# A change to a kernel

A Trainium2 kernel in raw Bass. Each change is traced through the code before it is run; then its result is given, and at the end why.

## The inputs

From the reference program:

~~~python
kernel_name = 'mk_xattn_ffn_d1_seqx_r4_ca4cc9'
~~~

The reference program's inputs, by name, type and shape:

~~~text
x: float32 [2, 512, 256]
ctx_1024: float32 [2, 1024, 256]
L0_xattn_W_Q: float32 [256, 256]
L0_xattn_b_Q: float32 [256]
L0_xattn_W_K: float32 [256, 256]
L0_xattn_b_K: float32 [256]
L0_xattn_W_V: float32 [256, 256]
L0_xattn_b_V: float32 [256]
L0_xattn_W_O: float32 [256, 256]
L0_xattn_b_O: float32 [256]
L0_ffn_router_w: float32 [8, 256]
L0_ffn_router_bias: float32 [8]
L0_ffn_sw1: float32 [256, 512]
L0_ffn_sw3: float32 [256, 512]
L0_ffn_sw2: float32 [512, 256]
L0_ffn_ew1: float32 [8, 256, 256]
L0_ffn_ew2: float32 [8, 256, 256]
~~~

## The kernel

This version passes the check below. Parts that the changes do not touch are left out, as marked.

~~~python
from contextlib import ExitStack
import concourse.bass as bass
from concourse import mybir
# ... lines 4 to 9 stand in the diff
P = 128
B, S, T, D = 2, 512, 1024, 256
NH, DK = 16, 16
NE, HS = 8, 512
HT = HS // P
N = 512
KT = D // P
GH = 4
NG = B * NH // GH
HG = NH // GH
QT = S // P
KP = T // P // 2
UG = GH * KP
# ... lines 23 to 26 left out
HP = P // 2
RSTEP = HP // DK
BIAS_ROW = TERMS
ZERO_ROW = BIAS_ROW + 2 * RSTEP
DVE_ENDS = 6
WARM = 16
EPS = 1e-5
# ... lines 34 to 41 stand in the diff
    jobs += [("K", 0, 1, 0), ("K", 0, 1, 1), ("Q", 0, 1, 0)]
    jobs += [("V", 0, i, 0) for i in range(4)] + [("T", 1, 0, 0), ("T", 1, 1, 0)]
# ... lines 44 to 50 left out
        return sum(1 for n in range(upto) if n % 4 == i)
    def around_unit(n):
        todo = []
# ... lines 54 to 88 left out
        if r == 14:
            todo += [("xpose2", 0)]
        if 17 <= r <= 20:
# ... lines 92 to 97 stand in the diff
    steps += [("job", 4), ("mid", 4), ("split", 4), ("job", 5), ("mid", 5), ("stats", 1), ("rstd", 1)]
    steps += [("job", 6), ("mid", 6), ("job", 7), ("mid", 7), ("norm1", 1), ("job", 8), ("job", 9)]
# ... lines 100 to 109 left out
    steps.append(("clear",))
    for n in range(NU + 6):
# ... lines 112 to 154 stand in the diff
            ring_at[("h", st[1])] = len(ring_at)
    tile_at = {}
    for st in steps:
        if st[0] == "unit":
            for i in range(2):
                tile_at[("score", st[1], i)] = len(tile_at)
        if st[0] == "negmax" and st[1] or st[0] == "sums" and st[1] < DVE_ENDS:
            tile_at[st] = len(tile_at)
# ... lines 163 to 176 stand in the diff
    def chunk_src(c):
# ... lines 178 to 181 left out
    with ExitStack() as ctx:
        def sb(name, shape, dt):
            return ctx.enter_context(nc.sbuf_tensor(name, shape, dt))
        def sem(name):
            return ctx.enter_context(nc.semaphore(name))
        psum = ctx.enter_context(nc.psum_tensor("psum", [P, 8, N], F32))
# ... lines 188 to 201 stand in the diff
        parts = [SWH[:, c, :].rearrange("p (i n) -> p i n", i=2) for c in range(PARTS_RING)]
# ... lines 203 to 208 left out
        ident = sb("ident", [P, P], F32)
        identb = sb("identb", [P, P], BF16)
        identr = sb("identr", [P, P], F32R)
        selr = sb("selr", [P, P], F32R)
        sel = sb("sel", [P, P], F32)
# ... lines 214 to 224 left out
        comb = sb("comb", [P, 8, NE], F32)
        one_rows = sb("one_rows", [P, 4], F32)
        one_col = sb("one_col", [P, 1], F32)
        exp_in = sb("exp_in", [P, 1], F32)
# ... lines 229 to 232 left out
        xn = sb("xn", [P, 8, D], F32)
# ... lines 234 to 242 left out
        U = [TMP[:, 0, :], TMP[:, 1, :]]
# ... lines 244 to 253 stand in the diff
        ld_w = [sem(f"ld_w{w}") for w in range(3)]
# ... lines 255 to 267 left out
        xn_ready = sem("xn_ready")
# ... lines 269 to 274 left out
        jobs_done = sem("jobs_done")
# ... lines 276 to 282 left out
        bias_loaded = [sem(f"bias_loaded{i}") for i in range(2)]
        ring_full = sem("ring_full")
        ring_empty = [sem(f"ring_empty{i}") for i in range(2)]
        negm_ready = sem("negm_ready")
        scores_done = sem("scores_done")
        exp_done = sem("exp_done")
        pv_done = sem("pv_done")
# ... lines 290 to 294 left out
        w_split = sem("w_split")
# ... lines 296 to 308 left out
        h_free = [sem(f"h_free{i}") for i in range(2)]
# ... lines 310 to 317 stand in the diff
        def slot_empty(st):
            return ring_empty[ring_at[st] % 2]
        def freed(st):
            return ring_empty[ring_at[st] % 2], ring_at[st] // 2 + 1
        def h_bank(p, i):
# ... lines 323 to 328 stand in the diff
        def _(sp):
            xt = x.rearrange("(b p t) d -> p b t d", b=B, p=P)
            sp.dma_start(x_sb[:, 0:4, :], xt[:, 0]).then_inc(ld_x[0], 16)
            sp.dma_start(wraw[:, WK], wkT).then_inc(ld_w[WK], 16)
            sp.dma_start(PB[:, 0, :], ctxT[0]).then_inc(ld_ctx[0], 16)
# ... lines 334 to 375 left out
                    sp.wait_ge(exp_done, tile_at[("negmax", g)] + 1)
# ... lines 377 to 385 left out
            def load_chunk(c):
                if c == 0:
                    for done in kq_stored[-PARTS_RING:]:
                        sp.wait_ge(done, 16)
                if c >= 2:
                    sp.wait_ge(w_split, c - 1)
                dst = RAW[:, c % 2, :]
                if c >= 4:
                    dst = dst.rearrange("p (k n) -> p k n", k=2)
                sp.dma_start(dst, chunk_src(c)).then_inc(wraw_loaded[c % 2], 16)
# ... lines 396 to 411 left out
            def sums_in(g):
                sp.wait_ge(su_split, g + 1)
                if g:
                    done = ("sums", g - 1)
# ... lines 416 to 444 stand in the diff
            pool.memset(mhalf[:, :], -0.5).then_inc(const_step, 1)
# ... lines 446 to 449 left out
            for k in range(4):
                pool.affine_select(out=one_rows[:, k:k + 1], in_=one_rows[:, k:k + 1], compare_op=ALU.not_equal,
                                   fill=1.0, base=-(HP * (k // 2) + BIAS_ROW + RSTEP * (k % 2)), pattern=[[0, 1]],
# ... lines 453 to 496 left out
                    pool.wait_ge(scores_done, tile_at[("negmax", g - 2)] + 1)
# ... lines 498 to 511 left out
            pool.wait_ge(xn_ready, 8)
            pool.wait_ge(ld_rows, 16)
            for t in range(8):
                pool.tensor_tensor(x_sb[:, t, :], x_sb[:, t, :], bo_sb[:, :], ALU.add).then_inc(bo_added, 1)
            def split_chunk(c):
                pool.wait_ge(wraw_loaded[c % 2], 16 * (c // 2 + 1))
# ... lines 518 to 530 stand in the diff
                pool.tensor_tensor(lo, RAW[:, c % 2, :], raw(hi), ALU.subtract).then_inc(w_split, 1)
            def split_reciprocals(g):
# ... lines 533 to 535 left out
                pool.tensor_scalar(rsum_hl[:, 0], rsum16[:, :], 1.0, 1.0, ALU.mult, ALU.mult).then_inc(pool_chain, 1)
                splits_done[0] += 1
# ... lines 538 to 543 stand in the diff
                        split_chunk(c)
                if g >= 2:
                    pool.wait_ge(exp_done, tile_at[("sums", g - 2)] + 1)
                    pool.tensor_tensor(RC, U[g % 2], RC, ALU.mult).then_inc(rc_scaled, 1)
# ... lines 548 to 554 left out
                if g >= 2:
                    pool.wait_ge(a_hi, g - 1)
                    pool.tensor_tensor(ao[(g - 2) % HG][1], RC, raw(ao[(g - 2) % HG][0]), ALU.subtract)\
# ... lines 558 to 567 stand in the diff
                it = splits[i]
                if it[0] == "w":
                    act.wait_ge(ld_w[it[1]], 16)
                    act.activation(w_hl[it[1]][0], wraw[:, it[1]], ACT.Copy).then_inc(split_hi, 1)
# ... lines 572 to 615 left out
            def hidden(p):
                tb, k = pairs[p]
                if p < 2:
                    act.wait_ge(ring_full, ring_at[("h", p)] + 1)
                else:
# ... lines 621 to 632 stand in the diff
            act.activation(KS[0][:, :, :].rearrange("p j t -> p (j t)"), one_col[:, 0:1].broadcast_to([P, GH * N]),
                           ACT.Copy).then_inc(ks_init, 1)
            for st in steps:
# ... lines 636 to 674 left out
                elif st[0] == "xpose2":
                    b = st[1]
                    act.wait_ge(ring_full, ring_at[st] + 1)
                    for i in range(2):
                        act.activation(xt_hl[0][:, i, b, :], ring_bank(st, i), ACT.Copy).then_inc(t2_hi, 1)
                elif st[0] == "router":
                    b = st[1]
                    act.wait_ge(rt_logits, b + 1)
                    act.activation(rt[b][:, 1], rt[b][:, 0], ACT.Exp, scale=-1.0)\
# ... lines 684 to 689 stand in the diff
            def link(ins):
                chain[0] += 1
                ins.then_inc(dve_chain, 1)
                dve.wait_ge(dve_chain, chain[0])
            def variances(b):
                ts = slice(4 * b, 4 * b + 4)
                for t in range(4 * b, 4 * b + 4):
                    last = dve.bn_aggr(mv[:, t, :], stats[:, t, :])
# ... lines 698 to 719 left out
            def job(n):
# ... lines 721 to 726 left out
                if kind in "KQ" and kq_of[jobs[n]] < PARTS_RING:
                    c = kq_of[jobs[n]]
                    dve.wait_ge(kq_hi, c + 1)
                    hi, lo = parts[c][:, 0, :], parts[c][:, 1, :]
                    dve.scalar_tensor_tensor(out=lo, in0=bank[n % 4][:, :], scalar=kq_bias(kind, m), in1=raw(hi),
                                             op0=ALU.add, op1=ALU.subtract).then_inc(job_free[n % 4], 1)
            def route(st):
# ... lines 734 to 736 left out
                dst = comb[:, ts, :]
# ... lines 738 to 743 stand in the diff
                dve.wait_ge(rt_logits, b + 1)
                dve.tensor_copy(rs[:, 0, 0:1], lg[:, 0, 0:1]).then_inc(slot_empty(st), 1)
                dve.wait_ge(rt_exp, b + 1)
                bc = lambda v: v.broadcast_to([P, 4, NE])
                col = lambda i: rs[:, i, ts].rearrange("p (t o) -> p t o", o=1)
# ... lines 749 to 753 left out
                def first_max(oh):
# ... lines 755 to 758 left out
                    link(dve.tensor_tensor(oh, w_, bc(col(1)), ALU.is_equal))
# ... lines 760 to 765 stand in the diff
                link(dve.tensor_scalar(col(5), col(4), 1e-9, None, ALU.is_gt))
# ... lines 767 to 771 left out
                link(dve.tensor_tensor(both, both, bc(col(7)), ALU.mult))
# ... lines 773 to 812 stand in the diff
                g, r = m // UG, m % UG
                if r == 0 and g >= 2:
                    dve.wait_ge(negm_ready, g - 1)
                ring_wait(("max", m))
# ... lines 817 to 826 left out
            for st in steps:
# ... lines 828 to 898 left out
                elif st[0] == "oproj":
# ... lines 900 to 902 left out
                    for i in range(2):
                        t = 4 * b + 2 * i
                        dst = x_sb[:, t:t + 2, :]
                        src = ring_bank(st, i).rearrange("p (t n) -> p t n", t=2)
                        last = dve.tensor_tensor(dst, src, dst, ALU.add)
# ... lines 908 to 915 stand in the diff
                for i, (u, v) in enumerate(((0, 0), (0, 1), (1, 0))):
                    r = pe.matmul(dst, a_hl[u], b_hl[v], start=first and i == 0, stop=last and i == 2)
                return r
            def job(n):
                kind, b, m, tb = jobs[n]
# ... lines 921 to 942 left out
                else:
                    pe.wait_ge(w_lo, 3)
                    pe.wait_ge(ctx_lo[b], 1 if m < 2 else 2)
                    for t in range(2):
                        c0 = (2 * m + t) % 4 * P
                        for kt in range(KT):
                            r = product(o[:, t * D:(t + 1) * D], [c[2 * b + m // 2][:, kt, c0:c0 + P] for c in ctx_hl],
                                        [w[:, kt, :] for w in w_hl[WV]], kt == 0, kt == KT - 1)
# ... lines 951 to 960 stand in the diff
                if ring_at[st] >= 2:
                    pe.wait_ge(slot_empty(st), ring_at[st] // 2)
# ... lines 963 to 975 left out
            def maxima(m, half):
# ... lines 977 to 979 left out
                return pe.matmul(ring_bank(("max", m), half), QS[s][rows, j, qt * P:(qt + 1) * P],
# ... lines 981 to 986 stand in the diff
                pe.matmul(bank[3], identb[:, :], RU[:, :].bitcast(BF16)[:, 0:N], start=True, stop=True)
            for st in steps:
# ... lines 989 to 1082 left out
                elif st[0] == "logits":
# ... lines 1084 to 1092 left out
                    if t == 3:
                        r.then_inc(ring_full, 1)
                elif st[0] == "h":
                    p = st[1]
# ... lines 1097 to 1111 stand in the diff
                    r.then_inc(h_full, 1)
                elif st[0] == "h_part":
                    p, i, kt = st[1:]
                    if (i, kt) == (0, 0):
# ... lines 1116 to 1118 left out
                        elif p == 2:
                            pe.wait_ge(exp_done, ALL_TILES)
                        else:
                            pe.wait_ge(u_ready, NG)
                    last = hidden_part(p, i, kt)
# ... lines 1124 to 1151 stand in the diff
    import concourse.bacc as _bacc
# ... lines 1153 to 1180 left out
    for name, v in data.items():
        v = _np.ascontiguousarray(v)
        arrays[f"in_{name}_dram"] = v
        args.append(nc.dram_tensor(f"in_{name}_dram", v.shape, _mybir.dt.from_np(v.dtype), kind="ExternalInput").ap())
    args.append(nc.dram_tensor("out_0_dram", (B * S, D), F32, kind="ExternalOutput").ap())
# ... lines 1186 to 1188 left out
~~~

## The check

Each version is built for the chip and then run in the instruction-level simulator with its race detector on. The run must end, and the outputs must be finite and agree with the reference within bounds. A version can fail by a data race, a semaphore race, a deadlock, NaN or inf, wrong values, a read of memory that it has not written, or a refusal by the build. The simulator fills memory that was never written with NaN and refuses most reads of bytes that still belong to an earlier tile.

## Change 1, to the kernel above

~~~diff
--- before.py
+++ after.py
@@ -4,6 +4,7 @@
 F32 = mybir.dt.float32
 F32R = mybir.dt.float32r
 BF16 = mybir.dt.bfloat16
+I32 = mybir.dt.int32
 ALU = mybir.AluOpType
 ACT = mybir.ActivationFunctionType
 AX = mybir.AxisListType
@@ -34,8 +35,12 @@
 PARTS_RING = 6
 SLOTS = 3
 PR = 8
-HR = 12
+NTL = 15
+XR = 8
+TR = 4
 EW = 8
+EXPERT = 2048
+SPARE = B * S
 def xattn_ffn(nc, x, ctxT, wqT, wkT, wvT, woP, smalls, bias_rows, sw1, sw3, sw2, ew1, ew2, out):
     splits = [("w", 0), ("c", 0, 0), ("c", 0, 1), ("w", 1), ("w", 2), ("c", 1, 0), ("c", 1, 1)]
     jobs = [("K", 0, 0, 0), ("T", 0, 0, 0), ("T", 0, 1, 0), ("K", 0, 0, 1), ("Q", 0, 0, 0)]
@@ -92,6 +97,8 @@
             todo += [("logits", 0, r - 17)]
         if r == 22:
             todo += [("router", 0)]
+        if r == 26:
+            todo += [("rank", 0), ("place", 0)]
         return todo
     steps = [("stats", 0), ("rstd", 0), ("split", 0), ("split", 1), ("norm1", 0), ("split", 2), ("split", 3)]
     steps += [("job", 0), ("job", 1), ("job", 2), ("mid", 0), ("mid", 1), ("mid", 2), ("job", 3), ("mid", 3)]
@@ -112,43 +119,48 @@
         if n < NU:
             steps.append(("unit", n, n + LEAD if n + LEAD < NU else None))
         steps += around_unit(n)
-    pairs = [(tb, k) for tb in range(2) for k in range(HT + NE)]
+    pairs = [(tb, k) for tb in range(2) for k in range(HT)]
     steps += [("h_part", i // 4, i % 4 // KT, i % KT) for i in range(8, 16)]
-    steps += [("h", 0), ("h", 1), ("oproj_part", 1), ("h", 2), ("h", 3)]
-    steps += [("sums", NG - 1), ("norm", NG - 1)]
-    for p in range(4, len(pairs)):
-        tb, k = pairs[p]
-        if p == 6:
-            steps += [("stats2", 1, t) for t in range(4)]
-        if p == 7:
-            steps += [("var2", 1)]
-        if p == 9:
+    steps += [("h", 0), ("h", 1), ("h", 2), ("h", 3), ("table", 0), ("index", 0), ("oproj_part", 1)]
+    steps += [("sums", NG - 1), ("norm", NG - 1), ("y", 0, 0), ("y", 0, 1), ("oproj", 1), ("y", 0, 2), ("y", 0, 3)]
+    def tile_steps(b, i):
+        return [(kind, NTL * b + i - d) for d, kind in enumerate(("tx", "th", "tt", "ty")) if 0 <= i - d < NTL]
+    for i in range(NTL + 3):
+        steps += tile_steps(0, i)
+        if i == 0:
+            steps += [("stats2", 1, t) for t in range(4)] + [("var2", 1)]
+        if i == 2:
             steps += [("norm2", 1)]
-        steps.append(("h", p))
-        if p == 4:
-            steps.append(("oproj", 1))
-        if p == 10:
+        if i == 3:
             steps += [("xpose2", 1)]
-        if p in (13, 14, 15):
-            steps += [("logits", 1, p - 13)]
-        if p == 15:
-            steps += [("logits", 1, 3), ("router", 1)]
-        if k == HT:
-            steps.append(("y", tb * (NE + 1)))
-        elif k > HT:
-            steps.append(("y", tb * (NE + 1) + k - HT))
-        elif k == 0:
-            steps.append(("y", tb * (NE + 1) - 1))
-    LAST_Y = 2 * (NE + 1) - 1
-    steps.append(("y", LAST_Y))
+        if i == 5:
+            steps += [("logits", 1, t) for t in range(4)]
+        if i == 6:
+            steps += [("router", 1)]
+        if i == 9:
+            steps += [("rank", 1)]
+        if i == 10:
+            steps += [("place", 1)]
+        if i == 16:
+            steps += [("table", 1), ("index", 1)]
+    steps += [("h", p) for p in range(4, 8)]
+    for i in range(NTL + 3):
+        steps += tile_steps(1, i)
+        if i == 4:
+            steps += [("combine", 0)]
+        if i >= NTL - 1:
+            steps += [("y", 1, i - NTL + 1)]
+    steps += [("combine", 1)]
     ring_at = {}
     for st in steps:
         if st[0] == "unit" and st[2] is not None:
             ring_at[("max", st[2])] = len(ring_at)
-        if st[0] in ("max", "oproj", "xpose2", "y") or st == ("negmax", 0):
+        if st[0] in ("max", "oproj", "xpose2", "rank", "table") or st == ("negmax", 0):
             ring_at[st] = len(ring_at)
         if st[0] == "sums" and st[1] >= DVE_ENDS:
             ring_at[st] = len(ring_at)
+        if st[0] == "y" and st[2] == 3:
+            ring_at[("y", st[1])] = len(ring_at)
         if st[0] == "logits" and st[2] == 0:
             ring_at[("router", st[1])] = len(ring_at)
         if st[0] == "h_part" and st[1] < 2 and st[2:] == (1, 1):
@@ -163,14 +175,8 @@
     ALL_TILES = len(tile_at)
     def tiles_upto(n):
         return tile_at[("score", n, 1)] + 1
-    def y_of_entry(i):
-        tb, k = i // (HT + 2 * NE), i % (HT + 2 * NE)
-        return tb * (NE + 1) + (0 if k < HT else 1 + (k - HT) // 2)
-    def entry_of_pair(p):
-        tb, k = pairs[p]
-        return tb * (HT + 2 * NE) + (k if k < HT else HT + 2 * (k - HT))
     NSW = 6
-    NCH = NSW + 2 * 2 * NE
+    NCH = NSW + 2 * NE
     sw_src = [sw1[0:P, :], sw1[P:D, :], sw3[0:P, :], sw3[P:D, :],
               sw2[0:2 * P, :].rearrange("(k p) n -> p k n", p=P), sw2[2 * P:, :].rearrange("(k p) n -> p k n", p=P)]
     EARLY = NSW + EW
@@ -188,14 +194,18 @@
         bank = [psum[:, i, :] for i in range(8)]
         acc = bank[3]
         x_sb = sb("x_sb", [P, 8, D], F32)
-        R1 = sb("R1", [P, 8, 1024], F32R)
+        EWT = sb("EWT", [P, 2 * NE, 1024], F32R)
+        R1 = EWT[:, 0:8, :]
         SWH = sb("SWH", [P, NSW, 1024], F32R)
         WH = sb("WH", [P, 10, N], F32R)
         XT = sb("XT", [P, 8, N], F32R)
         PB = sb("PB", [P, PR, 2 * N], F32)
         VA = sb("VA", [P, B, 8, NH, DK + 1], F32)
-        QS = [sb(f"QS{i}", [P, GH, S], F32R) for i in range(SLOTS)]
-        KS = [sb(f"KS{i}", [P, GH, T // 2], F32R) for i in range(SLOTS)]
+        S2 = sb("S2", [P, 4, 1024], F32R)
+        slots = [(EWT[:, 8 + 4 * i:10 + 4 * i, :], EWT[:, 10 + 4 * i:12 + 4 * i, :]) for i in range(2)]
+        slots.append((S2[:, 0:2, :], S2[:, 2:4, :]))
+        QS = [q.rearrange("p a b -> p (a b)").rearrange("p (j t) -> p j t", j=GH) for q, _ in slots]
+        KS = [k.rearrange("p a b -> p (a b)").rearrange("p (j t) -> p j t", j=GH) for _, k in slots]
         RAW = sb("RAW", [P, 2, N], F32)
         TMP = sb("TMP", [P, 3, N], F32)
         RU = sb("RU", [P, N], F32R)
@@ -244,10 +254,34 @@
         RC = TMP[:, 2, :]
         kq_sum = U
         ao = [[WH[:, 2 * i + u, :] for u in range(2)] for i in range(3)] + [[XT[:, 1, :], XT[:, 3, :]]]
-        hid = [[t[:, 2 * i + u, :] for u in range(2)] for s in (2, 0, 1) for t in (QS[s], KS[s]) for i in range(2)]
+        hid = [[t[:, 2 * i + u, :] for u in range(2)] for t in (QS[2], KS[2]) for i in range(2)]
+        EWf = EWT[:, :, :].rearrange("p a b -> p (a b)")
+        va = [VA[:, b].rearrange("p t h d -> p (t h d)") for b in range(B)]
+        xg = [va[0][:, i * D:(i + 1) * D] for i in range(XR)]
+        ys = [va[1][:, i * D:(i + 1) * D] for i in range(TR)]
+        hs = [va[1][:, (TR + i) * D:(TR + i + 1) * D] for i in range(TR)]
+        pbt = [WH[:, 2 * i:2 * i + 2, :].rearrange("p w (u k n) -> p w u k n", u=2, k=KT) for i in range(TR)]
+        yk = PB[:, 0:4, 0:N]
+        work = [xn[:, 4 * (1 - b):4 * (2 - b), :].rearrange("p a b -> p (a b)") for b in range(B)]
+        onehot = [w[:, 320:832].bitcast(BF16).rearrange("p (i n) -> p i n", i=8) for w in work]
+        token = [w[:, 832:952].bitcast(BF16).rearrange("p (i n) -> p i n", i=8) for w in work]
+        lower = sb("lower", [P, P], BF16)
+        ones = identb
+        before = sb("before", [P, NE, NE], F32)
+        steps128 = sb("steps128", [P, 4], F32)
+        spare = sb("spare", [P, NTL], F32)
+        lane = exp_in
+        column = sel
+        kept = va[0][:, XR * D:]
+        gk = kept[:, 0:16].rearrange("p (b k t) -> p b k t", b=B, k=2)
+        gidx, sidx, texp = (kept[:, 16 + 30 * i:46 + 30 * i].bitcast(I32).rearrange("p (b i) -> p b i", b=B)
+                            for i in range(3))
+        both_b = sb("both_b", [P, 4, NE], BF16)
         rt = [xn[:, 4 * (1 - b):4 * (2 - b), :].rearrange("p a b -> p (a b)")[:, 0:10 * 4 * NE]
               .rearrange("p (i t e) -> p i t e", i=10, e=NE) for b in range(B)]
         qs_d = nc.dram_tensor("qs_d", (B, 2, 2, DK, 2, GH, N), F32, kind="Internal").ap()
+        xn_d = [nc.dram_tensor(f"xn_d{b}", (S, D), F32, kind="Internal").ap() for b in range(B)]
+        ys_d = [nc.dram_tensor(f"ys_d{b}", (SPARE + NTL * P, D), F32, kind="Internal").ap() for b in range(B)]
         ks_d = nc.dram_tensor("ks_d", (B, 2, 2, 2, DK, 2, GH, N), F32, kind="Internal").ap()
         ld_x = [sem(f"ld_x{b}") for b in range(B)]
         ld_ctx = [sem(f"ld_ctx{i}") for i in range(3)]
@@ -310,8 +344,26 @@
         g_ready = sem("g_ready")
         ht_ready = sem("ht_ready")
         stored = sem("stored")
-        half_full = sem("half_full")
-        half_final = sem("half_final")
+        order_consts = sem("order_consts")
+        both_ready = sem("both_ready")
+        texp_ready = sem("texp_ready")
+        place_ready = sem("place_ready")
+        index_ready = sem("index_ready")
+        xn_stored = [sem(f"xn_stored{b}") for b in range(B)]
+        xg_loaded = [sem(f"xg_loaded{i}") for i in range(XR)]
+        ys_stored = [sem(f"ys_stored{i}") for i in range(TR)]
+        yk_loaded = [sem(f"yk_loaded{i}") for i in range(2)]
+        combined = sem("combined")
+        x_turned = sem("x_turned")
+        x_hi = sem("x_hi")
+        x_lo = sem("x_lo")
+        h_done = sem("h_done")
+        gelu_done = sem("gelu_done")
+        h_turned = sem("h_turned")
+        h_hi = sem("h_hi")
+        h_lo = sem("h_lo")
+        y_done = sem("y_done")
+        y_out = sem("y_out")
         block = ctx.enter_context(nc.Block())
         def ring_bank(st, i=0):
             return bank[4 + 2 * (ring_at[st] % 2) + i]
@@ -323,6 +375,10 @@
             return ring_bank(("h", p), i) if p < 2 else bank[2 * (p % 2) + i]
         def stack_count(g):
             return 16 * (3 * TERMS * (g // SLOTS + 1) + 2 * (g // SLOTS) + (2 if g % SLOTS else 0))
+        def turned(i):
+            return bank[i][:, 0:D].rearrange("p (k n) -> p k n", k=KT)
+        def ys_count(i, b):
+            return 16 * sum(1 for n in range(NTL * (b + 1)) if n % TR == i)
         def kq_bias(kind, m):
             return bqk[:, m:m + 1] if kind == "Q" else bqk[:, 2 + m:3 + m]
         @block.sync
@@ -416,29 +472,44 @@
                     sp.wait_ge(*((scores_done, tile_at[done] + 1) if done in tile_at else (ring_full, ring_at[done] + 1)))
                 for i in range(2):
                     sp.dma_start(raw(RU[DK + i::32, :]), raw(rsum_hl[:, i, :])).then_inc(ru_loaded, 16)
+            def store_xn(b):
+                sp.wait_ge(xn_ready, 12 + 4 * b)
+                sp.dma_start(xn_d[b].rearrange("(p t) d -> p t d", p=P), xn[:, 4 * b:4 * b + 4, :])\
+                    .then_inc(xn_stored[b], 16)
             for g in range(NG):
                 if g and g + 2 < NG:
                     load_stack(g + 2)
+                if g == NG - 1:
+                    store_xn(0)
                 if g:
                     sums_out(g - 1)
                 if g + 1 < NG:
                     load_bias(g + 1)
                 if g:
                     sums_in(g - 1)
-                for c in range(2 * g, min(2 * g + 2, EARLY)):
+                for c in range(2 * g, 2 * g + 2):
                     load_chunk(c)
+            for c in range(2 * NG, EARLY + 4):
+                load_chunk(c)
             sums_out(NG - 1)
             sums_in(NG - 1)
-            for c in range(EARLY, NCH):
+            for c in range(EARLY + 4, NCH):
                 load_chunk(c)
+            store_xn(1)
             ot = out.rearrange("(b p t) d -> p b t d", b=B, p=P)
-            sp.wait_ge(*freed(("y", NE)))
-            sp.dma_start(ot[:, 0], x_sb[:, 0:4, :]).then_inc(stored, 16)
-            sp.wait_ge(half_final, 1)
-            sp.dma_start(ot[:, 1, 0:2, :], x_sb[:, 4:6, :]).then_inc(stored, 16)
-            sp.wait_ge(*freed(("y", LAST_Y)))
-            sp.dma_start(ot[:, 1, 2:4, :], x_sb[:, 6:8, :]).then_inc(stored, 16)
-            sp.wait_ge(stored, 48)
+            for b in range(B):
+                for i in range(TR):
+                    sp.wait_ge(ys_stored[i], ys_count(i, b))
+                if b:
+                    sp.wait_ge(combined, 2)
+                src = ys_d[b][0:SPARE, :].rearrange("(k p t) d -> p k (t d)", k=2, t=4)
+                for i in range(2):
+                    sp.dma_start(yk[:, 2 * i:2 * i + 2, :], src[:, :, i * N:(i + 1) * N]).then_inc(yk_loaded[i], 16)
+                for i in range(2):
+                    sp.wait_ge(combined, 2 * b + i + 1)
+                    t = 4 * b + 2 * i
+                    sp.dma_start(ot[:, b, 2 * i:2 * i + 2, :], x_sb[:, t:t + 2, :]).then_inc(stored, 16)
+            sp.wait_ge(stored, 64)
         @block.gpsimd
         def _(pool):
             pool.memset(exp_in[:, :], 0.0).then_inc(exp_zero, 1)
@@ -518,13 +589,14 @@
                 if c < NSW:
                     hi, lo = SWH[:, c, 0:N], SWH[:, c, N:]
                 else:
-                    s = (c - NSW) % EW
-                    hi, lo = R1[:, s, 0:N], R1[:, s, N:]
+                    s = c - NSW
+                    hi, lo = EWT[:, s, 0:N], EWT[:, s, N:]
                     if c == NSW:
                         pool.wait_ge(jobs_done, NJ)
-                    if c >= EARLY:
-                        q = (c - EARLY) // 2
-                        pool.wait_ge(ring_full, ring_at[("y", q // NE * (NE + 1) + 1 + q % NE)] + 1)
+                    if c == EARLY:
+                        pool.wait_ge(scores_done, tiles_upto(UG * (NG - 1) - 1))
+                    if c == EARLY + 4:
+                        pool.wait_ge(scores_done, ALL_TILES)
                 pool.tensor_scalar(hi, RAW[:, c % 2, :], 1.0, 1.0, ALU.mult, ALU.mult).then_inc(pool_chain, 1)
                 splits_done[0] += 1
                 pool.wait_ge(pool_chain, splits_done[0])
@@ -538,6 +610,23 @@
                 pool.wait_ge(pool_chain, splits_done[0])
                 pool.tensor_tensor(rsum_hl[:, 1], rsum16[:, :], raw(rsum_hl[:, 0]), ALU.subtract)\
                     .then_inc(su_split, 1)
+            col_i, step_i = column[:, :].bitcast(I32), steps128[:, :].bitcast(I32)
+            spare_i, lane_i = spare[:, :].bitcast(I32), lane[:, :].bitcast(I32)
+            pool.iota(col_i, pattern=[[1, P]], base=0, channel_multiplier=0).then_inc(order_consts, 1)
+            pool.iota(step_i, pattern=[[P, 4]], base=0, channel_multiplier=0).then_inc(order_consts, 1)
+            pool.iota(spare_i, pattern=[[P, NTL]], base=SPARE, channel_multiplier=1).then_inc(order_consts, 1)
+            pool.iota(lane_i, pattern=[[0, 1]], base=0, channel_multiplier=1).then_inc(order_consts, 1)
+            pool.wait_ge(jobs_done, 1)
+            pool.memset(ones[:, :], 1.0).then_inc(order_consts, 1)
+            pool.memset(lower[:, :], 1.0).then_inc(order_consts, 1)
+            pool.memset(before[:, :, :], 1.0).then_inc(order_consts, 1)
+            pool.wait_ge(order_consts, 7)
+            for whole, out_f in ((col_i, column), (step_i, steps128), (spare_i, spare), (lane_i, lane)):
+                pool.tensor_copy(out_f[:, :], whole).then_inc(order_consts, 1)
+            pool.affine_select(out=lower[:, :], in_=lower[:, :], compare_op=ALU.is_gt, fill=0.0, base=0,
+                               pattern=[[1, P]], channel_multiplier=-1).then_inc(order_consts, 1)
+            pool.affine_select(out=before[:, :, :], in_=before[:, :, :], compare_op=ALU.is_gt, fill=0.0, base=0,
+                               pattern=[[1, NE], [-1, NE]], channel_multiplier=0).then_inc(order_consts, 1)
             for g in range(NG):
                 for c in range(2 * g - 2, min(2 * g, EARLY)):
                     if c >= 0:
@@ -558,10 +647,32 @@
                         .then_inc(a_lo, 1)
                 if 0 < g <= DVE_ENDS:
                     split_reciprocals(g - 1)
+            def gather(n):
+                b, i = n // NTL, n % NTL
+                if i == 0:
+                    pool.wait_ge(index_ready, b + 1)
+                    pool.wait_ge(xn_stored[b], 16)
+                    pool.wait_ge(pv_done, 4 * HG * KP)
+                if n >= XR:
+                    pool.wait_ge(x_turned, n - XR + 1)
+                pool.indirect_dma_start(xg[n % XR], None, xn_d[b], bass.IndirectOffsetOnAxis(gidx[:, b, i:i + 1], 0))\
+                    .then_inc(xg_loaded[n % XR], 16)
+            def scatter(n):
+                b, i = n // NTL, n % NTL
+                pool.wait_ge(y_out, n + 1)
+                pool.indirect_dma_start(ys_d[b], bass.IndirectOffsetOnAxis(sidx[:, b, i:i + 1], 0), ys[n % TR], None)\
+                    .then_inc(ys_stored[n % TR], 16)
             for c in range(EARLY, NCH):
-                if c == EARLY + 4:
+                split_chunk(c)
+            for b in range(B):
+                for i in range(5):
+                    gather(NTL * b + i)
+                if b == 0:
                     guess_rstd(4, slice(4, 8))
-                split_chunk(c)
+                for i in range(NTL):
+                    if i + 5 < NTL:
+                        gather(NTL * b + i + 5)
+                    scatter(NTL * b + i)
         @block.scalar
         def _(act):
             def split_high(i):
@@ -621,12 +732,33 @@
                     act.wait_ge(h_full, p - 1)
                 if p == 0:
                     act.wait_ge(pv_done, 4 * (NU // 4 - 1))
-                for i in range(1 if k < HT else 2):
-                    e = entry_of_pair(p) + i
-                    if e >= 4:
-                        act.wait_ge(ht_ready, e - 3)
-                    act.activation(PB[:, e % 4, N:], h_bank(p, i), ACT.Silu if k < HT else ACT.Gelu)\
-                       .then_inc(g_ready, 1)
+                e = HT * tb + k
+                if e >= 4:
+                    act.wait_ge(ht_ready, e - 3)
+                act.activation(PB[:, e % 4, N:], h_bank(p, 0), ACT.Silu).then_inc(g_ready, 1)
+            def tile(kind, n):
+                if kind == "tx":
+                    act.wait_ge(x_turned, n + 1)
+                    if n >= TR:
+                        act.wait_ge(h_done, n - TR + 1)
+                    elif n == 0:
+                        act.wait_ge(ring_full, ring_at[("oproj", 1)] + 1)
+                    act.activation(pbt[n % TR][:, 0, 0], turned(0), ACT.Copy).then_inc(x_hi, 1)
+                elif kind == "th":
+                    act.wait_ge(h_done, n + 1)
+                    if n >= TR:
+                        act.wait_ge(h_turned, n - TR + 1)
+                    act.activation(hs[n % TR], bank[1][:, 0:D], ACT.Gelu).then_inc(gelu_done, 1)
+                elif kind == "tt":
+                    act.wait_ge(h_turned, n + 1)
+                    if n >= TR:
+                        act.wait_ge(y_done, n - TR + 1)
+                    act.activation(pbt[n % TR][:, 1, 0], turned(2), ACT.Copy).then_inc(h_hi, 1)
+                else:
+                    act.wait_ge(y_done, n + 1)
+                    if n >= TR:
+                        act.wait_ge(ys_stored[n % TR], 16 * (n // TR))
+                    act.activation(ys[n % TR], bank[3][:, 0:D], ACT.Copy).then_inc(y_out, 1)
             act.wait_ge(exp_zero, 1)
             act.activation(exp_in[:, :], exp_in[:, :], ACT.Exp)
             act.wait_ge(one_sum, 1)
@@ -684,6 +816,8 @@
                        .then_inc(rt_exp, 1)
                 elif st[0] == "h":
                     hidden(st[1])
+                elif st[0] in ("tx", "th", "tt", "ty"):
+                    tile(*st)
         @block.vector
         def _(dve):
             chain = [0]
@@ -738,6 +872,8 @@
                 if b == 0:
                     dve.wait_ge(consts, 12)
                     dve.wait_ge(ld_rows, 16)
+                else:
+                    dve.wait_ge(xn_stored[0], 16)
                 ring_wait(st)
                 src = ring_bank(st)
                 dve.tensor_copy(lg, src[:, 0:4 * NE].rearrange("p (t e) -> p t e", e=NE)).then_inc(rt_logits, 1)
@@ -760,6 +896,7 @@
                 first_max(oh)
                 link(dve.scalar_tensor_tensor(out=sel_, in0=oh, scalar=-1e30, in1=sel_, op0=ALU.mult, op1=ALU.add))
                 first_max(oh2)
+                dve.tensor_tensor(both_b[:, :, :], oh, oh2, ALU.add).then_inc(both_ready, 1)
                 link(dve.tensor_tensor(both, oh, oh2, ALU.add))
                 link(dve.tensor_tensor(prod, both, s_, ALU.mult))
                 link(dve.tensor_reduce(col(4), prod, AX.X, ALU.add))
@@ -773,40 +910,109 @@
                 link(dve.tensor_tensor(dst, prod, both, ALU.add))
             def hidden(p):
                 tb, k = pairs[p]
-                for i in range(1 if k < HT else 2):
-                    e = entry_of_pair(p) + i
-                    gt = PB[:, e % 4, N:]
-                    hi, lo = hid[e % HR]
-                    dve.wait_ge(g_ready, e + 1)
-                    if k < HT:
-                        emptied, count = freed(("h", p)) if p < 2 else (h_free[p % 2], shared_before(pairs, p))
-                        dve.tensor_tensor(gt, gt, h_bank(p, 1), ALU.mult).then_inc(emptied, 1)
-                        dve.wait_ge(emptied, count)
-                    if e >= HR:
-                        dve.wait_ge(ring_full, ring_at[("y", y_of_entry(e - HR))] + 1)
-                    elif e == 0:
-                        dve.wait_ge(scores_done, ALL_TILES)
-                    link(dve.tensor_copy(hi, gt))
-                    dve.tensor_tensor(lo, gt, raw(hi), ALU.subtract).then_inc(ht_ready, 1)
-            def add_y(y):
-                tb, k = y // (NE + 1), y % (NE + 1)
-                if y == LAST_Y:
-                    dve.wait_ge(half_full, 1)
-                else:
-                    ring_wait(("y", y))
+                e = HT * tb + k
+                gt = PB[:, e % 4, N:]
+                hi, lo = hid[k]
+                dve.wait_ge(g_ready, e + 1)
+                emptied, count = freed(("h", p)) if p < 2 else (h_free[p % 2], shared_before(p))
+                dve.tensor_tensor(gt, gt, h_bank(p, 1), ALU.mult).then_inc(emptied, 1)
+                dve.wait_ge(emptied, count)
+                if e == 0:
+                    dve.wait_ge(scores_done, ALL_TILES)
+                elif e == HT:
+                    dve.wait_ge(ring_full, ring_at[("y", 0)] + 1)
+                link(dve.tensor_copy(hi, gt))
+                dve.tensor_tensor(lo, gt, raw(hi), ALU.subtract).then_inc(ht_ready, 1)
+            def add_y(tb):
+                ring_wait(("y", tb))
                 for t in range(4):
-                    if y == LAST_Y and t == 2:
-                        last.then_inc(half_final, 1)
-                        ring_wait(("y", y))
-                    src = ring_bank(("y", y), t // 2)[:, (t % 2) * D:(t % 2 + 1) * D]
+                    src = ring_bank(("y", tb), t // 2)[:, (t % 2) * D:(t % 2 + 1) * D]
                     dst = x_sb[:, 4 * tb + t, :]
-                    if k == 0:
-                        last = dve.tensor_tensor(dst, src, dst, ALU.add)
-                    else:
-                        last = dve.scalar_tensor_tensor(out=dst, in0=src, scalar=comb[:, 4 * tb + t, k - 1:k],
-                                                        in1=dst, op0=ALU.mult, op1=ALU.add)
-                last.then_inc(slot_empty(("y", y)), 1)
-                dve.wait_ge(*freed(("y", y)))
+                    last = dve.tensor_tensor(dst, src, dst, ALU.add)
+                last.then_inc(slot_empty(("y", tb)), 1)
+                dve.wait_ge(*freed(("y", tb)))
+            def place(b):
+                w = work[b]
+                rk, tiles, first, ends = w[:, 0:40], w[:, 40:48], w[:, 48:56], w[:, 56:64]
+                pos, col = w[:, 64:72], w[:, 72:80]
+                over, inside, many = w[:, 256:288], w[:, 288:320], w[:, 320:832]
+                oh = [rt[b][:, 6 + k] for k in range(2)]
+                if b == 0:
+                    dve.wait_ge(order_consts, 13)
+                    dve.wait_ge(pv_done, 4 * HG * KP)
+                    dve.wait_ge(bias_loaded[(NG - 1) % 2], 64 * (NG // 2))
+                ring_wait(("rank", b))
+                dve.tensor_copy(rk, ring_bank(("rank", b))[:, 0:40]).then_inc(slot_empty(("rank", b)), 1)
+                dve.wait_ge(*freed(("rank", b)))
+                last1 = lambda v, n: v.rearrange("p (a o) -> p a o", o=1).broadcast_to([P, v.shape[1], n])
+                mid1 = lambda v, n: v.rearrange("p (o a) -> p o a", o=1).broadcast_to([P, n, v.shape[1]])
+                cube = lambda lo, a, n: many[:, lo:lo + a * n].rearrange("p (a n) -> p a n", n=n)
+                link(dve.tensor_tensor(cube(0, NE, 4), last1(rk[:, 32:40], 4), mid1(steps128[:, :], NE), ALU.is_gt))
+                link(dve.tensor_reduce(tiles, cube(0, NE, 4), AX.X, ALU.add))
+                link(dve.tensor_tensor(cube(32, NE, NE), before[:, :, :], mid1(tiles, NE), ALU.mult))
+                link(dve.tensor_reduce(first, cube(32, NE, NE), AX.X, ALU.add))
+                link(dve.tensor_tensor(ends, first, tiles, ALU.add))
+                link(dve.tensor_tensor(cube(96, NTL, NE), last1(column[:, 0:NTL], NE), mid1(ends, NTL), ALU.is_ge))
+                link(dve.tensor_reduce(many[:, 216:231], cube(96, NTL, NE), AX.X, ALU.add))
+                dve.tensor_scalar(texp[:, b, :], many[:, 216:231], float(NE - 1), float(EXPERT), ALU.min, ALU.mult)\
+                   .then_inc(texp_ready, 1)
+                link(dve.tensor_tensor(cube(232, 32, 3), last1(rk[:, 0:32], 3), mid1(steps128[:, 1:4], 32), ALU.is_ge))
+                link(dve.tensor_reduce(over, cube(232, 32, 3), AX.X, ALU.add))
+                link(dve.scalar_tensor_tensor(out=inside, in0=over, scalar=-float(P), in1=rk[:, 0:32],
+                                              op0=ALU.mult, op1=ALU.add))
+                link(dve.tensor_tensor(cube(328, 4, NE), over.rearrange("p (t e) -> p t e", e=NE), mid1(first, 4), ALU.add))
+                for k in range(2):
+                    ks = slice(4 * k, 4 * k + 4)
+                    dve.tensor_tensor(cube(360, 4, NE), oh[k], inside.rearrange("p (t e) -> p t e", e=NE), ALU.mult)
+                    dve.tensor_tensor(cube(392, 4, NE), oh[k], cube(328, 4, NE), ALU.mult)
+                    link(dve.tensor_tensor(cube(424, 4, NE), oh[k], comb[:, 4 * b:4 * b + 4, :], ALU.mult))
+                    dve.tensor_reduce(pos[:, ks], cube(360, 4, NE), AX.X, ALU.add)
+                    dve.tensor_reduce(col[:, ks], cube(392, 4, NE), AX.X, ALU.add)
+                    link(dve.tensor_reduce(gk[:, b, k], cube(424, 4, NE), AX.X, ALU.add))
+                for i in range(8):
+                    dve.tensor_scalar(onehot[b][:, i, :], column[:, :], pos[:, i:i + 1], None, ALU.is_equal)
+                    dve.tensor_scalar(token[b][:, i, 0:NTL], column[:, 0:NTL], col[:, i:i + 1], lane[:, :],
+                                      ALU.is_equal, ALU.mult)
+                    last = dve.tensor_scalar(token[b][:, i, NTL:], column[:, 0:NTL], col[:, i:i + 1], float(i + 1),
+                                             ALU.is_equal, ALU.mult)
+                last.then_inc(place_ready, 1)
+            def index(b):
+                w = work[b]
+                ring_wait(("table", b))
+                row, which, late, at, none = (w[:, NTL * i:NTL * (i + 1)] for i in range(5))
+                dve.tensor_copy(w[:, 0:2 * NTL], ring_bank(("table", b))[:, 0:2 * NTL])\
+                   .then_inc(slot_empty(("table", b)), 1)
+                dve.wait_ge(*freed(("table", b)))
+                dve.tensor_scalar(none, which, 0.5, None, ALU.is_lt)
+                link(dve.tensor_scalar(late, which, 4.5, None, ALU.is_gt))
+                link(dve.scalar_tensor_tensor(out=at, in0=row, scalar=4.0, in1=which, op0=ALU.mult, op1=ALU.add))
+                link(dve.scalar_tensor_tensor(out=at, in0=late, scalar=-4.0, in1=at, op0=ALU.mult, op1=ALU.add))
+                link(dve.tensor_scalar(at, at, -1.0, 0.0, ALU.add, ALU.max))
+                dve.tensor_copy(gidx[:, b, :], at)
+                link(dve.scalar_tensor_tensor(out=late, in0=late, scalar=float(S), in1=at, op0=ALU.mult, op1=ALU.add))
+                link(dve.tensor_tensor(none, none, spare[:, :], ALU.mult))
+                dve.tensor_tensor(sidx[:, b, :], late, none, ALU.add).then_inc(index_ready, 1)
+            def combine(b):
+                for i in range(2):
+                    dve.wait_ge(yk_loaded[i], 16 * (b + 1))
+                    for k in range(2):
+                        for t in range(2):
+                            dst = x_sb[:, 4 * b + 2 * i + t, :]
+                            last = dve.scalar_tensor_tensor(out=dst, in0=yk[:, 2 * i + k, t * D:(t + 1) * D],
+                                                            scalar=gk[:, b, k, 2 * i + t:2 * i + t + 1], in1=dst,
+                                                            op0=ALU.mult, op1=ALU.add)
+                        if k == 0:
+                            link(last)
+                    last.then_inc(combined, 1)
+            def tile(kind, n):
+                if kind == "tx":
+                    dve.wait_ge(x_hi, n + 1)
+                    dve.tensor_tensor(pbt[n % TR][:, 0, 1], turned(0), raw(pbt[n % TR][:, 0, 0]), ALU.subtract)\
+                       .then_inc(x_lo, 1)
+                elif kind == "tt":
+                    dve.wait_ge(h_hi, n + 1)
+                    dve.tensor_tensor(pbt[n % TR][:, 1, 1], turned(2), raw(pbt[n % TR][:, 1, 0]), ALU.subtract)\
+                       .then_inc(h_lo, 1)
             def ring_wait(st):
                 dve.wait_ge(ring_full, ring_at[st] + 1)
             def maxima(m):
@@ -908,8 +1114,16 @@
                     last.then_inc(slot_empty(st), 1)
                 elif st[0] == "h":
                     hidden(st[1])
-                elif st[0] == "y":
+                elif st[0] == "y" and st[2] == 3:
                     add_y(st[1])
+                elif st[0] == "place":
+                    place(st[1])
+                elif st[0] == "index":
+                    index(st[1])
+                elif st[0] == "combine":
+                    combine(st[1])
+                elif st[0] in ("tx", "tt"):
+                    tile(*st)
         @block.tensor
         def _(pe):
             def product(dst, a_hl, b_hl, first=True, last=True):
@@ -951,10 +1165,7 @@
                 r.then_inc(jobs_done, 1)
             def hidden_part(p, i, kt):
                 tb, k = pairs[p]
-                if k < HT:
-                    w, c0 = SWH[:, 2 * i + kt, :], k * P
-                else:
-                    w, c0 = R1[:, (2 * (tb * NE + k - HT)) % EW, :], kt * D + i * P
+                w, c0 = SWH[:, 2 * i + kt, :], k * P
                 return product(h_bank(p, i), [w[:, u * N + c0:u * N + c0 + P] for u in range(2)],
                                [v[:, kt, tb, :] for v in xt_hl], kt == 0, kt == KT - 1)
             def ring_wait(st):
@@ -981,6 +1192,48 @@
                                  KS[s][rows, j, :], start=True, stop=True)
             def stack_wait(g):
                 pe.wait_ge(stk_loaded[g % SLOTS], stack_count(g))
+            expert_at = []
+            def weights(n, w, kt):
+                at = expert_at[n] + w * 2 * N + kt * D
+                return [EWf[:, bass.ds(at + u * N, D)] for u in range(2)]
+            def tile(kind, n):
+                m = n % TR
+                if kind == "tx":
+                    pe.wait_ge(xg_loaded[n % XR], 16 * (n // XR + 1))
+                    if n % NTL == 0:
+                        pe.wait_ge(h_free[0], shared_before(2 if n == 0 else 6))
+                    else:
+                        pe.wait_ge(x_lo, n)
+                    for kt in range(KT):
+                        r = pe.transpose(bank[0][:, kt * P:(kt + 1) * P], xg[n % XR][:, kt * P:(kt + 1) * P], ident[:, :])
+                    r.then_inc(x_turned, 1)
+                elif kind == "th":
+                    pe.wait_ge(x_lo, n + 1)
+                    if n == 0:
+                        pe.wait_ge(w_split, NCH)
+                    if n % NTL:
+                        pe.wait_ge(gelu_done, n)
+                    for kt in range(KT):
+                        r = product(bank[1][:, 0:D], [pbt[m][:, 0, u, kt, :] for u in range(2)], weights(n, 0, kt),
+                                    kt == 0, kt == KT - 1)
+                    r.then_inc(h_done, 1)
+                elif kind == "tt":
+                    pe.wait_ge(gelu_done, n + 1)
+                    if n % NTL == 0:
+                        pe.wait_ge(h_free[1], shared_before(3 if n == 0 else 7))
+                    else:
+                        pe.wait_ge(h_lo, n)
+                    for kt in range(KT):
+                        r = pe.transpose(bank[2][:, kt * P:(kt + 1) * P], hs[m][:, kt * P:(kt + 1) * P], ident[:, :])
+                    r.then_inc(h_turned, 1)
+                else:
+                    pe.wait_ge(h_lo, n + 1)
+                    if n % NTL:
+                        pe.wait_ge(y_out, n)
+                    for kt in range(KT):
+                        r = product(bank[3][:, 0:D], [pbt[m][:, 1, u, kt, :] for u in range(2)], weights(n, 1, kt),
+                                    kt == 0, kt == KT - 1)
+                    r.then_inc(y_done, 1)
             pe.wait_ge(consts, 2)
             pe.wait_ge(ru_zero, 1)
             for _ in range(WARM):
@@ -1097,15 +1350,14 @@
                     tb, k = pairs[p]
                     if p < 4:
                         continue
-                    if tb and k == 0:
-                        pe.wait_ge(*freed(("xpose2", 1)))
-                    if pairs[p - 2][1] < HT:
-                        pe.wait_ge(h_free[p % 2], shared_before(pairs, p - 2))
+                    if p == 4:
+                        pe.wait_ge(x_lo, NTL)
+                        pe.wait_ge(gelu_done, NTL)
+                    elif p == 5:
+                        pe.wait_ge(h_lo, NTL)
+                        pe.wait_ge(y_out, NTL)
                     else:
-                        pe.wait_ge(g_ready, entry_of_pair(p - 2) + 2)
-                    q = tb * NE + k - HT
-                    if k >= 4:
-                        pe.wait_ge(w_split, NSW + 2 * q + 2)
+                        pe.wait_ge(h_free[p % 2], shared_before(p - 2))
                     for i in range(2):
                         for kt in range(KT):
                             r = hidden_part(p, i, kt)
@@ -1124,28 +1376,48 @@
                     if (i, kt) == (1, 1):
                         last.then_inc(ring_full if p < 2 else h_full, 1)
                 elif st[0] == "y":
-                    y = st[1]
-                    tb, k = y // (NE + 1), y % (NE + 1)
+                    tb, t = st[1:]
+                    if t == 0:
+                        ring_wait(("y", tb))
+                        pe.wait_ge(ht_ready, HT * tb + HT)
+                    o = ring_bank(("y", tb), t // 2)[:, (t % 2) * D:(t % 2 + 1) * D]
+                    for i in range(HT):
+                        w, c0 = SWH[:, 4 + i // 2, :], (i % 2) * D
+                        r = product(o, [h[:, t * P:(t + 1) * P] for h in hid[i]],
+                                    [w[:, u * N + c0:u * N + c0 + D] for u in range(2)], i == 0, i == HT - 1)
+                    if t == 3:
+                        r.then_inc(ring_full, 1)
+                elif st[0] == "rank":
+                    b = st[1]
                     ring_wait(st)
-                    ents = [tb * (HT + 2 * NE) + i for i in (range(4) if k == 0 else (2 + 2 * k, 3 + 2 * k))]
-                    pe.wait_ge(ht_ready, ents[-1] + 1)
+                    pe.wait_ge(order_consts, 13)
+                    pe.wait_ge(both_ready, b + 1)
+                    o = ring_bank(st)
                     for t in range(4):
-                        o = ring_bank(st, t // 2)[:, (t % 2) * D:(t % 2 + 1) * D]
-                        for i, e in enumerate(ents):
-                            if k == 0:
-                                w, c0 = SWH[:, 4 + i // 2, :], (i % 2) * D
-                            else:
-                                w, c0 = R1[:, (2 * (tb * NE + k - 1) + 1) % EW, :], i * D
-                            r = product(o, [h[:, t * P:(t + 1) * P] for h in hid[e % HR]],
-                                        [w[:, u * N + c0:u * N + c0 + D] for u in range(2)],
-                                        i == 0, i == len(ents) - 1)
-                        if y == LAST_Y and t == 1:
-                            r.then_inc(half_full, 1)
+                        pe.matmul(o[:, t * NE:(t + 1) * NE], lower[:, :], both_b[:, t, :], start=True, stop=t == 0)
+                        for i in range(t):
+                            pe.matmul(o[:, t * NE:(t + 1) * NE], ones[:, :], both_b[:, i, :], start=False, stop=i == t - 1)
+                    for t in range(4):
+                        r = pe.matmul(o[:, 4 * NE:5 * NE], ones[:, :], both_b[:, t, :], start=t == 0, stop=t == 3)
                     r.then_inc(ring_full, 1)
+                elif st[0] == "table":
+                    b = st[1]
+                    ring_wait(st)
+                    pe.wait_ge(place_ready, b + 1)
+                    for i in range(8):
+                        r = pe.matmul(ring_bank(st)[:, 0:2 * NTL], onehot[b][:, i, :], token[b][:, i, :],
+                                      start=i == 0, stop=i == 7)
+                    r.then_inc(ring_full, 1)
+                    pe.wait_ge(texp_ready, b + 1)
+                    expert_at.extend(nc.values_load_multi_w_load_instructions(
+                        texp[0:1, b, :], engines=[mybir.EngineType.PE], min_val=0, max_val=EXPERT * (NE - 1),
+                        skip_runtime_bounds_check_because="a count of at most NE - 1 times EXPERT")[1])
+                elif st[0] in ("tx", "th", "tt", "ty"):
+                    tile(*st)
 def raw(ap):
     return ap.bitcast(F32)
-def shared_before(pairs, p):
-    return sum(1 for i in range(2, p + 1) if i % 2 == p % 2 and pairs[i][1] < HT)
+def shared_before(p):
+    return sum(1 for i in range(2, p + 1) if i % 2 == p % 2)
 _OUTS = [((1024, 256), 'float32')]
 def kernel(**inputs):
     import numpy as _np
~~~

### Trace

**1. The diff, in order.**
- Constants and `I32`: NTL=15, XR=8, TR=4, EXPERT=2048, SPARE=1024.
- Steps: `rank`/`place` at r==26; the dense expert pairs become `table`, `index`, tile steps `tx th tt ty` and `combine`. `pairs` shrinks to 8.
- Chunks: NCH=6+16=22.
- Buffers: EWT takes R1 and QS/KS slots 0 and 1; S2 is slot 2. Aliases lie over VA, WH, PB, xn, sel, exp_in and identb. DRAM gains `xn_d` and `ys_d`.
- Semaphores for the tile pipeline are added; the `half_*` ones go.
- SP, Pool, ACT, DVE and PE get the store/gather/scatter, tile, place, index and combine code.

**2. Space.** Old R1 (32 KiB) plus three QS/KS pairs (48 KiB) is 80 KiB; EWT (64) plus S2 (16) is 80. Additions are `lower` 256 B, `before` 256, `steps128` 16, `spare` 60, `both_b` 64, before any padding. The whole sum cannot be formed, and growth is under 1 KiB.

**3. Is EWT overwritten under a reader?** Chunks 6..13 go to EWT 0..7 after `jobs_done, NJ`. Chunks 14..17 go to 8..11, which is slot 0 (groups 0, 3, 6). The line `scores_done, tiles_upto(UG * (NG - 1) - 1)` covers units 0..111, so group 6. Chunks 18..21 go to slot 1 (groups 1, 4, 7) after ALL_TILES. `hid` uses S2 under ALL_TILES. The largest PE offset is 7·2048+1024+512+256, plus 256, which is 16384: exactly the end.

**4. Does SP's chunk loading block?** SP now loads 14, 15 at g=7 and 16, 17 before `sums_out(7)`. Load 16 needs w_split 15, so chunk 14 split. Pool reaches it after its g loop, whose printed g=7 waits include those on sums 5 and `a_hi, 6`; SP has issued `sums_in(6)` by then. Chunk 18's split needs only scores. No cycle in the printed lines.

**5. Constants.** `order_consts` is 4 iotas + 3 memsets = 7, then 4 copies + 2 selects = 13, matching both waits. `lane` is exp_in, which ACT's warm `Exp` rewrites with no increment. Can iota meet it? Pool first passes `xn_ready, 8`; `norm1` 1 stands after DVE's job 0, which waits `kq_hi`, incremented by ACT after the Exp; ACT is a strict FIFO, as the Trainium skill's TensorE page says. That closes it if the unprinted norm runs in step order on DVE or ACT. `identb` is overwritten after `jobs_done, 1`, beyond the warm-up matmuls. The readers of `sel` are not printed.

**6. Rank matmuls.** `lower[p,m]` keeps m−p>0: an exclusive rank. Each t opens with start=True after the previous group closed; the clear drops bits, not data, as the PSUM page of the Trainium skill states. The totals group comes last. Correct.

**7. Place arithmetic.** `tiles` counts thresholds 0, 128, 256, 384 exceeded, i.e. ceil(c/128). The sum over 8 experts of 1024 entries is at most 15 = NTL. `before` gives an exclusive prefix. Cubes end at 32, 96, 216, 231, 328, 360, 392, 424, 456, all below 512. `onehot` overlays `many`, but only after the last linked `gk` reduce. `token` takes 8·30 bf16 = 120 words, 832:952. `rt` rows 6 and 7 (192:256) stay clear of 0:80 and 256:320.

**8. Index.** Token t of partition p: which=4k+t+1; at=4p+t; sidx adds 512 for k=1. An empty row gives at=0 and sidx=spare, at most 1024+1919, inside 2944 rows, and each is unique. `xn_d` "(p t) d" and `ys_d` "(k p t) d" use the same order. `none` at 60:75 covers old `pos` after its last read. gk, gidx, sidx, texp end at 106 of 128 words in `kept`, after `pv_done` 64 for batch 0.

**9. Could `place(0)` deadlock?** DVE waits `bias_loaded[1], 64*4`. `load_bias` has a wait on `exp_done` of `("negmax", g)`, so group 7's maxima must already be past on DVE if each bias load counts 64. The offset defining r, LEAD and the counts are left out, so neither order can be shown. Printed lines do not establish a fault here.

**10. Ring order.** With table0 at r, then sums7 r+1, oproj1 r+2, y0 r+3. PE starts y0 before oproj1, but in the other slot, whose previous user is sums7; its slot wait covers that. `ring_full` increments at y t=3, after oproj, as numbered. `oproj_part` shares table0's slot, which `index(0)` frees with no later PE dependence.

**11. Tile banks 0..3.** Trip n=0: tx waits h_free[0]≥1 (p=2), tt waits h_free[1]≥1 (p=3). Middle n=7: tx waits x_lo 7, th gelu_done 7, tt h_lo 7, ty y_out 7: every reader of each bank is past. p=4 waits x_lo and gelu_done 15; p=5 waits h_lo and y_out 15. n=15 waits counts 3 and 3 (p=6, 7). So no bank is shared in time.

**12. Removed `freed(("xpose2", 1))` wait.** PE's p=4 reads XT of batch 1. DVE emits x_lo 15 at i=14, after its `xpose2` work at i=3, so `pe.wait_ge(x_lo, NTL)` carries it.

**13. SBUF tile slots.** `pbt` reuse waits h_done/y_done n−3, hs h_turned n−3, xg x_turned n−7, ys ys_stored 16·(n//4). First `pbt` write follows oproj1's ring_full. For SP's batch-0 wait, ys_stored[3] is 48; scatter 15 needs ACT to see 48 first, so no other increment meets it. `yk` is PB's lower half, `hidden` uses the upper; batch 1 waits combined 2.

**14. Cross-engine order at the ends.** Pool gathers 0..4, then guess_rstd; DVE needs only tx0 before `var2`. SP has issued all chunk loads before `store_xn(1)`, while th0 waits w_split 22. Gather 15 needs index_ready 2, reached at i=16 of loop 0. Router 1 overwrites xn 0:4 after xn_stored[0]. `combine(1)` follows add_y's freed wait. No cycle appears.

**15. Registers.** 15 loads per half, each preceded by `texp_ready`; few from the first half remain live. The Trainium skill does not say how many registers PE has.

**16. Weighing.** Nothing printed is broken. The riskiest new access is the expert split over KS/QS slots, closed by the two `scores_done` waits in `split_chunk`; the open risk is the `bias_loaded` wait in step 9. The forecast is a pass.

Verdict before the run: it passes the check (chance of passing: 70 in 100).

### Result

The version passed the check. It also gave the right result on a Trainium2 chip.

## Why change 1 passed

A near version deadlocked:

~~~text
DeadlockException: Deadlock detected!
simulate(): machine quiescent with 5 timeline(s) still parked — deadlock:
  Core 0: PE waits for DVE, DVE waits for PE.
  Core 0: PE is stuck at I-5056 (EventSemaphore, just before kernel.py:1133): ring_empty1 (Sem157) is 68 and must be >= 69. DVE I-2691 (TensorCopy, kernel.py:985) would add 1, but comes 4 instructions after I-2684, where DVE is stuck; 3 more instructions would add to it.
  Core 0: DVE is stuck at I-2684 (EventSemaphore, just before kernel.py:1094): ring_full (Sem155) is 136 and must be >= 137. PE I-5095 (Matmult, kernel.py:1309) would add 1, but comes 38 instructions after I-5056, where PE is stuck; 8 more instructions would add to it.
[cut]
~~~

From that version to this one:

~~~diff
--- before.py
+++ after.py
@@ -122,7 +122,6 @@
     pairs = [(tb, k) for tb in range(2) for k in range(HT)]
     steps += [("h_part", i // 4, i % 4 // KT, i % KT) for i in range(8, 16)]
-    steps += [("h", 0), ("h", 1), ("oproj_part", 1), ("h", 2), ("h", 3)]
-    steps += [("sums", NG - 1), ("norm", NG - 1), ("table", 0), ("index", 0)]
-    steps += [("y", 0, t) for t in range(4)] + [("oproj", 1)]
+    steps += [("h", 0), ("h", 1), ("h", 2), ("h", 3), ("table", 0), ("index", 0), ("oproj_part", 1)]
+    steps += [("sums", NG - 1), ("norm", NG - 1), ("y", 0, 0), ("y", 0, 1), ("oproj", 1), ("y", 0, 2), ("y", 0, 3)]
     def tile_steps(b, i):
         return [(kind, NTL * b + i - d) for d, kind in enumerate(("tx", "th", "tt", "ty")) if 0 <= i - d < NTL]
@@ -161,5 +160,5 @@
         if st[0] == "sums" and st[1] >= DVE_ENDS:
             ring_at[st] = len(ring_at)
-        if st[0] == "y" and st[2] == 0:
+        if st[0] == "y" and st[2] == 3:
             ring_at[("y", st[1])] = len(ring_at)
         if st[0] == "logits" and st[2] == 0:
@@ -167,5 +166,4 @@
         if st[0] == "h_part" and st[1] < 2 and st[2:] == (1, 1):
             ring_at[("h", st[1])] = len(ring_at)
-    print([(k,v) for k,v in ring_at.items() if v>124])
     tile_at = {}
     for st in steps:
~~~

The fragile place is the two-slot PSUM ring at the batch hand-over. On PE, `("oproj_part", 1)` runs early but needs the slot numbered for `("oproj", 1)`. The code's rule decides: `pe.wait_ge(slot_empty(st), ring_at[st] // 2)` must not count on an entry PE fills later.

In the near version the numbers run sums 7, table 0, y 0, oproj 1. The message fits 136 to 139: PE parks for `ring_empty1` at 69 = 139 // 2, and DVE parks for `ring_full` at 137, the entry at 136. The missing increment is a DVE TensorCopy, likely `index(0)` freeing table 0's slot. PE issues table 0 and sums 7 only after `oproj_part`, so each waits for the other.

This version places `("table", 0), ("index", 0), ("oproj_part", 1)` in that order, and `st[0] == "y" and st[2] == 3` numbers y 0 after oproj 1: table, sums, oproj, y. Now `oproj_part` reuses table 0's slot, filled earlier on PE and freed by `index(0)`. Numbering y at t == 0 with the new order would give oproj 1 the slot of sums 7, which PE issues later (not run). y 0 takes that slot after sums 7 instead.

The trace in hindsight. The forecast was right. Step 10 decided it: it recounted r to r+3 and named `index(0)` as freeing the slot of `oproj_part`. Step 16 then named another access, the expert split, as riskiest.

One statement is false, in step 4: "Chunk 18's split needs only scores". `ALL_TILES` is `len(tile_at)`, which also counts negmax and sums tiles, and the split waits for `wraw_loaded` too, whose load SP issues after `sums_in(NG - 1)`; the pass shows that no cycle follows from it.

Steps 4, 5 and 9 leaned on left-out lines. The result settles the `bias_loaded` doubt of step 9, the `exp_in` and `sel` doubts of step 5 and the register doubt of step 15 for this build, as far as the run exercised them.

To carry over. When steps of a two-slot ring are reordered and one step starts work early in a slot numbered for a later step, list the ring numbers and check that the entry two before it is both issued on the same engine and freed without anything that engine issues afterwards.
